# A change to a kernel

A Trainium2 kernel in raw Bass. Each change is traced through the code before it is run; then its result is given, and at the end why.

## The inputs

The reference program's inputs, by name, type and shape:

~~~text
r_dense_features: float32 [512, 128]
ids: int32 [512, 26]
tbl_0: float32 [1000, 128]
tbl_1: float32 [1000, 128]
tbl_2: float32 [12500, 128]
tbl_3: float32 [125000, 128]
tbl_4: float32 [1000, 128]
tbl_5: float32 [1250, 128]
tbl_6: float32 [12500, 128]
tbl_7: float32 [1000, 128]
tbl_8: float32 [12500, 128]
tbl_9: float32 [12500, 128]
tbl_10: float32 [1250, 128]
tbl_11: float32 [12500, 128]
tbl_12: float32 [1000, 128]
tbl_13: float32 [1250, 128]
tbl_14: float32 [1250, 128]
tbl_15: float32 [1000, 128]
tbl_16: float32 [1000, 128]
tbl_17: float32 [12500, 128]
tbl_18: float32 [12500, 128]
tbl_19: float32 [1250, 128]
tbl_20: float32 [1250, 128]
tbl_21: float32 [12500, 128]
tbl_22: float32 [1250, 128]
tbl_23: float32 [1000, 128]
tbl_24: float32 [1000, 128]
tbl_25: float32 [1250, 128]
W_top1: float32 [479, 512]
b_top1: float32 [512]
W_top2: float32 [512, 256]
b_top2: float32 [256]
W_top3: float32 [256, 1]
~~~

## The kernel

This version passes the check below.

~~~python
import concourse.bass as bass
from concourse import mybir
from contextlib import ExitStack
P = 128
D = 128
TILES = 4
NF = 27
SLOTS = (NF - 1) // 2
NPAIR = NF * SLOTS
ZC = 3
ZP = NPAIR // ZC
H1, H2 = 512, 256
N1, N2 = H1 // P, H2 // P
QUADS = 4
QG = P // QUADS
HALVES = 2
GH = QG // HALVES
TR = 125
ROWS = [1000, 1000, 12500, 125000, 1000, 1250, 12500, 1000, 12500, 12500, 1250, 12500, 1000, 1250,
        1250, 1000, 1000, 12500, 12500, 1250, 1250, 12500, 1250, 1000, 1000, 1250]
N_ONEHOT = 10
ONEHOT = sorted(range(len(ROWS)), key=lambda f: ROWS[f])[:N_ONEHOT]
GATHERED = [f for f in range(len(ROWS)) if f not in ONEHOT]
ORDER = [0] + [1 + f for f in ONEHOT + GATHERED]
GRP = 4
GROUPS = [GATHERED[i:i + GRP] for i in range(0, len(GATHERED), GRP)]
KMAX = max(ROWS[f] for f in ONEHOT) // TR
KH = KMAX // 2
TB = 3
RING = 2
OHB = 4
C_ID = 0
C_ROW = C_ID + P
C_NEG = C_ROW + 18
C_FAR = C_NEG + 18
C_LAST = C_FAR + SLOTS
C_END = C_LAST + SLOTS
def row_at(k, row, base):
    at = base + (0 if k == 8 else 8) + row
    return slice(at, at + 1)
def partner(k, i):
    if i == k:
        return NF - 1
    return k if k < i <= k + SLOTS else k + SLOTS
def build(nc, dense, ids, ids_rows, tables, consts, w1z, w1d, b1, w2, b2, w3, z_dram, out):
    f32, f32r, i32 = mybir.dt.float32, mybir.dt.float32r, mybir.dt.int32
    ALU, ACT = mybir.AluOpType, mybir.ActivationFunctionType
    steps, early = [("dense",)], N_ONEHOT - len(GROUPS)
    for j in range(N_ONEHOT):
        steps.append(("onehot", j))
        if j >= early:
            steps.append(("group", 0, j - early))
    steps.append(("gram", 0))
    for t in range(1, TILES):
        steps += [("group", t, g) for g in range(len(GROUPS))] + [("gram", t), ("mlp", t - 1)]
    steps.append(("mlp", TILES - 1))
    moves = [s for s in steps if s[0] in ("dense", "onehot", "group")]
    by_dve = [n for n, s in enumerate(moves) if s[0] == "group" and s[2] % 2 == 0]
    with ExitStack() as ctx:
        def sb(name, shape, dt=f32):
            return ctx.enter_context(nc.sbuf_tensor(name, shape, dt))
        def sem(name):
            return ctx.enter_context(nc.semaphore(name))
        ids_sb = sb("ids_sb", [P, TILES, len(ROWS)], i32)
        const_sb = sb("const_sb", [P, C_END])
        dense_sb = sb("dense_sb", [P, TILES, D])
        dense_t = sb("dense_t", [D, TILES, P])
        emb = sb("emb", [P, TILES, len(GATHERED), D])
        cols = sb("cols", [D, TILES, P, NF])
        ids_row = sb("ids_row", [P, TB, TILES * P], i32)
        table = sb("table", [TR, TB, KMAX, D])
        table_hi = sb("table_hi", [TR, 2, KMAX, D], f32r)
        table_lo = sb("table_lo", [TR, 2, KMAX, D], f32r)
        onehot = sb("onehot", [TR, OHB, KH, TILES * P], f32r)
        distance = sb("distance", [TR, 2, TILES * P])
        z = sb("z", [P, 2, SLOTS, QG])
        zt = sb("zt", [P, 2, ZC, P])
        w1z_sb = sb("w1z_sb", [P, ZC, H1])
        w1d_sb = sb("w1d_sb", [D, H1])
        w2_sb = sb("w2_sb", [P, N1, H2])
        b2_sb = sb("b2_sb", [P, N2])
        w3_sb = sb("w3_sb", [P, N2])
        h1 = sb("h1", [P, N1, P])
        h2 = sb("h2", [P, N2, P])
        y_sb = sb("y_sb", [P, TILES])
        def bank(name):
            return ctx.enter_context(nc.psum_tensor(name, [P, 512], f32))
        ring = [bank(f"ring{i}") for i in range(RING)]
        gram = [bank(f"gram{i}") for i in range(HALVES)]
        h1_ps = [bank(f"h1_ps{i}") for i in range(2)]
        h2_ps = [bank(f"h2_ps{i}") for i in range(N2)]
        ident = const_sb[:, C_ID:C_ID + P]
        s_ids, s_const, s_dense, s_w1, s_w2 = map(sem, ("s_ids", "s_const", "s_dense", "s_w1", "s_w2"))
        s_gather = [[sem(f"s_gather{t}_{g}") for g in range(len(GROUPS))] for t in range(TILES)]
        s_table = [sem(f"s_table{i}") for i in range(TB)]
        s_idrow = [sem(f"s_idrow{i}") for i in range(TB)]
        s_hi, s_lo, s_oh = sem("s_hi"), sem("s_lo"), sem("s_oh")
        s_dist, s_oha = sem("s_dist"), sem("s_oha")
        s_ohused = sem("s_ohused")
        s_full = sem("s_full")
        s_act, s_dve = sem("s_act"), sem("s_dve")
        s_clear = sem("s_clear")
        s_ones = sem("s_ones")
        s_gram = sem("s_gram")
        s_near, s_far, s_z = sem("s_near"), sem("s_far"), sem("s_z")
        s_store = [sem(f"s_store{i}") for i in range(2)]
        s_zt = [sem(f"s_zt{i}") for i in range(2)]
        s_h1m, s_h1 = sem("s_h1m"), sem("s_h1")
        s_h1d = sem("s_h1d")
        s_h2m, s_h2, s_h2d = sem("s_h2m"), sem("s_h2"), sem("s_h2d")
        s_ym, s_y, s_out = sem("s_ym"), sem("s_y"), sem("s_out")
        def empties(n):
            if n in by_dve:
                return s_dve, by_dve.index(n) + 1
            return s_act, n + 1 - len([m for m in by_dve if m < n])
        def filled(n):
            if moves[n][0] == "onehot":
                return s_ohused, 2 * (moves[n][1] + 1)
            return s_full, len([m for m in moves[:n + 1] if m[0] != "onehot"])
        def ktiles(j):
            return ROWS[ONEHOT[j]] // TR
        def column_out(n):
            s = moves[n]
            if s[0] == "group":
                at = 1 + N_ONEHOT + GRP * s[2]
                return cols[:, s[1], :, at:at + len(GROUPS[s[2]])].rearrange("d p f -> d f p")
            return cols[:, :, :, 0 if s[0] == "dense" else 1 + s[1]]
        def column_in(n):
            s = moves[n]
            if s[0] == "group":
                k = len(GROUPS[s[2]])
                return ring[n % RING][:, 0:k * P].rearrange("d (f p) -> d f p", p=P)
            return ring[n % RING][:, :].rearrange("d (t p) -> d t p", p=P)
        def z_rows(t):
            return z_dram[t].rearrange("(k i) (q g) -> q i k g", i=NF, q=QUADS)
        block = ctx.enter_context(nc.Block())
        @block.sync
        def _(sp):
            def load_table(j):
                k = ktiles(j)
                if j >= TB:
                    sp.wait_ge(s_lo, j - TB + 1)
                    sp.wait_ge(s_oh, 2 * (j - TB + 1))
                    sp.wait_ge(s_oha, 2 * (j - TB + 1))
                sp.dma_start(ids_row[:, j % TB, :],
                             ids_rows[ONEHOT[j]:ONEHOT[j] + 1, :].to_broadcast([P, TILES * P])
                             ).then_inc(s_idrow[j % TB], 16)
                rows = tables[ONEHOT[j]].rearrange("(p k) d -> p k d", k=k)
                for a, b in ((0, TR // 16 * 16), (TR // 16 * 16, TR)):
                    sp.dma_start(table[a:b, j % TB, 0:k, :], rows[a:b]).then_inc(s_table[j % TB], 16)
            for j in range(N_ONEHOT // 2):
                load_table(j)
            sp.dma_start(w1z_sb[0:ZP, :, :], w1z).then_inc(s_w1, 16)
            sp.dma_start(w1z_sb[ZP:ZP + 1, 0, :], b1).then_inc(s_w1, 16)
            sp.dma_start(w1d_sb[:], w1d).then_inc(s_w1, 16)
            sp.dma_start(w2_sb[:], w2.rearrange("(k p) n -> p k n", p=P)).then_inc(s_w2, 16)
            sp.dma_start(b2_sb[:], b2).then_inc(s_w2, 16)
            sp.dma_start(w3_sb[:], w3).then_inc(s_w2, 16)
            for j in range(N_ONEHOT // 2, N_ONEHOT):
                load_table(j)
            sp.wait_ge(s_ones, 1)
            for t in range(TILES):
                sp.wait_ge(s_z, HALVES * (t + 1))
                for q in (range(QUADS) if t < TILES - 1 else range(QUADS // 2)):
                    sp.dma_start(z_rows(t)[q], z[32 * q:32 * q + NF, t % 2]).then_inc(s_store[t % 2], 16)
                sp.wait_ge(s_store[t % 2], 16 * QUADS * (t // 2 + 1))
                if t >= 2:
                    sp.wait_ge(s_h1m, 2 * (t - 1))
                sp.dma_start(zt[0:ZP, t % 2], z_dram[t].rearrange("(c p) b -> p c b", p=ZP)
                             ).then_inc(s_zt[t % 2], 16)
            sp.wait_ge(s_y, TILES)
            sp.dma_start(out.rearrange("(p t) o -> p (t o)", t=TILES), y_sb[:]).then_inc(s_out, 16)
            sp.wait_ge(s_out, 16)
        @block.gpsimd
        def _(pool):
            pool.wait_ge(s_ids, 16)
            for t in range(TILES):
                for n, f in enumerate(GATHERED):
                    nc.gpsimd.indirect_dma_start(
                        emb[:, t, n, :], None, tables[f],
                        bass.IndirectOffsetOnAxis(ap=ids_sb[:, t, f:f + 1], axis=0),
                    ).then_inc(s_gather[t][n // GRP], 16)
        @block.tensor
        def _(pe):
            n = 0
            def claim():
                if n >= RING:
                    pe.wait_ge(*empties(n - RING))
            pe.wait_ge(s_const, 16)
            for s in steps:
                if s[0] == "dense":
                    pe.wait_ge(s_dense, 16)
                    for t in range(TILES):
                        last = nc.tensor.transpose(ring[0][:, t * P:(t + 1) * P], dense_sb[:, t, :], ident)
                    last.then_inc(s_full, 1)
                    n += 1
                elif s[0] == "onehot":
                    j, k = s[1], ktiles(s[1])
                    claim()
                    pe.wait_ge(s_hi, j + 1)
                    pe.wait_ge(s_lo, j + 1)
                    for half in range(2):
                        pe.wait_ge(s_oh, 2 * j + half + 1)
                        for c in range(k // 2):
                            if c == k // 2 - 1:
                                pe.wait_ge(s_oha, 2 * j + half + 1)
                            row = half * (k // 2) + c
                            for part in (table_hi, table_lo):
                                last = nc.tensor.matmul(
                                    ring[n % RING][:, :], part[:, j % 2, row, :],
                                    onehot[:, (2 * j + half) % OHB, c, :],
                                    start=(row == 0 and part is table_hi),
                                    stop=(row == k - 1 and part is table_lo))
                        if half == 0:
                            last.then_inc(s_ohused, 1)
                    last.then_inc(s_ohused, 1)
                    n += 1
                elif s[0] == "group":
                    _, t, g = s
                    claim()
                    pe.wait_ge(s_gather[t][g], 16 * len(GROUPS[g]))
                    for i in range(len(GROUPS[g])):
                        last = nc.tensor.transpose(ring[n % RING][:, i * P:(i + 1) * P],
                                                   emb[:, t, GRP * g + i, :], ident)
                    last.then_inc(s_full, 1)
                    n += 1
                elif s[0] == "gram":
                    t = s[1]
                    at = max(m for m in range(len(moves)) if moves[m][:2] == ("group", t))
                    for engine in (True, False):
                        pe.wait_ge(*empties(max(m for m in range(at + 1) if (m in by_dve) == engine)))
                    if t == 0:
                        pe.wait_ge(s_clear, 1)
                    for half in range(HALVES):
                        if t:
                            pe.wait_ge(s_z, HALVES * (t - 1) + half + 1)
                        for g in range(GH):
                            for q in range(QUADS):
                                x = cols[:, t, QG * q + GH * half + g, :]
                                last = nc.tensor.matmul(
                                    gram[half][32 * q:32 * q + NF, NF * g:NF * (g + 1)], x, x,
                                    start=True, stop=True, tile_position=(0, 32 * q))
                        last.then_inc(s_gram, 1)
                else:
                    t = s[1]
                    if t == 0:
                        pe.wait_ge(s_w1, 48)
                        pe.wait_ge(s_w2, 48)
                    if t:
                        pe.wait_ge(s_h1, t)
                        pe.wait_ge(s_h1d, t)
                    for m in range(N1):
                        o = h1_ps[m // 2][:, (m % 2) * P:(m % 2 + 1) * P]
                        nc.tensor.matmul(o, w1d_sb[:, m * P:(m + 1) * P], dense_t[:, t, :],
                                         start=(m % 2 == 0), stop=False, skip_group_check=True)
                    pe.wait_ge(s_zt[t % 2], 16 * (t // 2 + 1))
                    for m in range(N1):
                        o = h1_ps[m // 2][:, (m % 2) * P:(m % 2 + 1) * P]
                        for c in range(ZC):
                            k = ZP + 1 if c == 0 else ZP
                            last = nc.tensor.matmul(o, w1z_sb[0:k, c, m * P:(m + 1) * P],
                                                    zt[0:k, t % 2, c, :], start=False,
                                                    stop=(c == ZC - 1), skip_group_check=True)
                        if m % 2:
                            last.then_inc(s_h1m, 1)
                    for m in range(N2):
                        if m == 0 and t:
                            pe.wait_ge(s_h2, t)
                            pe.wait_ge(s_h2d, t)
                            pe.wait_ge(s_y, t)
                        for c in range(N1):
                            if m == 0 and c == 0:
                                pe.wait_ge(s_h1, t + 1)
                            if m == 0 and c == 2:
                                pe.wait_ge(s_h1d, t + 1)
                            last = nc.tensor.matmul(h2_ps[m][:, 0:P], w2_sb[:, c, m * P:(m + 1) * P],
                                                    h1[:, c, :], start=(c == 0), stop=(c == N1 - 1))
                        last.then_inc(s_h2m, 1)
                    for m in range(N2):
                        pe.wait_ge(*((s_h2, t + 1) if m == 0 else (s_h2d, t + 1)))
                        last = nc.tensor.matmul(h2_ps[0][:, P:P + 1], h2[:, m, :], w3_sb[:, m:m + 1],
                                                start=(m == 0), stop=(m == N2 - 1))
                    last.then_inc(s_ym, 1)
        @block.scalar
        def _(act):
            act.dma_start(ids_sb[:], ids).then_inc(s_ids, 16)
            act.dma_start(const_sb[:], consts).then_inc(s_const, 16)
            act.dma_start(dense_sb[:], dense.rearrange("(p t) d -> p t d", t=TILES)).then_inc(s_dense, 16)
            def share(j):
                k = ktiles(j)
                act.wait_ge(s_idrow[j % TB], 16 * (j // TB + 1))
                if j:
                    act.wait_ge(s_oha, 2 * j)
                for half in range(2):
                    row = (half + 1) * (k // 2) - 1
                    nc.scalar.activation(distance[:, half, :], ids_row[0:TR, j % TB, :], ACT.Abs,
                                         bias=const_sb[0:TR, row_at(k, row, C_NEG)]).then_inc(s_dist, 1)
                for half in range(2):
                    h = 2 * j + half
                    if h >= OHB:
                        act.wait_ge(s_ohused, h - OHB + 1)
                    act.wait_ge(s_dist, h + 1)
                    nc.scalar.activation(onehot[:, h % OHB, k // 2 - 1, :], distance[:, half, :], ACT.Relu,
                                         bias=1.0, scale=-1.0).then_inc(s_oha, 1)
            def part_hi(j):
                act.wait_ge(s_table[j % TB], 32 * (j // TB + 1))
                if j >= 2:
                    act.wait_ge(s_ohused, 2 * (j - 1))
                nc.scalar.activation(table_hi[:, j % 2, 0:ktiles(j), :], table[:, j % TB, 0:ktiles(j), :],
                                     ACT.Copy).then_inc(s_hi, 1)
            part_hi(0)
            act.wait_ge(s_const, 16)
            share(0)
            n = 0
            for s in steps:
                if s in moves:
                    if s[0] == "dense":
                        act.wait_ge(s_full, n + 1)
                        nc.scalar.activation(dense_t[:], column_in(n), ACT.Copy)
                    if s[0] == "onehot" and s[1] + 1 < N_ONEHOT:
                        part_hi(s[1] + 1)
                        share(s[1] + 1)
                    if n not in by_dve:
                        act.wait_ge(*filled(n))
                        nc.scalar.activation(column_out(n), column_in(n), ACT.Copy).then_inc(s_act, 1)
                    n += 1
                elif s == ("gram", TILES - 1):
                    act.wait_ge(s_z, HALVES * TILES)
                    for q in range(QUADS // 2, QUADS):
                        act.dma_start(z_rows(s[1])[q], z[32 * q:32 * q + NF, s[1] % 2]).then_inc(s_store[s[1] % 2], 16)
                elif s[0] == "mlp":
                    t = s[1]
                    act.wait_ge(s_h1m, 2 * t + 1)
                    if t:
                        act.wait_ge(s_h2m, N2 * t)
                    nc.scalar.activation(h1[:, 0:2, :], h1_ps[0][:, 0:2 * P].rearrange("p (m b) -> p m b", b=P),
                                         ACT.Relu).then_inc(s_h1, 1)
                    act.wait_ge(s_h2m, N2 * t + 1)
                    if t:
                        act.wait_ge(s_ym, t)
                    nc.scalar.activation(h2[:, 0, :], h2_ps[0][:, 0:P], ACT.Relu,
                                         bias=b2_sb[:, 0:1]).then_inc(s_h2, 1)
        @block.vector
        def _(dve):
            for half in range(HALVES):
                last = nc.vector.memset(gram[half][:, :], 0.0)
            last.then_inc(s_clear, 1)
            nc.vector.memset(zt[96:P, :, :, :], 1.0).then_inc(s_ones, 1)
            dve.wait_ge(s_const, 16)
            def prepare(j):
                k = ktiles(j)
                dve.wait_ge(s_table[j % TB], 32 * (j // TB + 1))
                dve.wait_ge(s_hi, j + 1)
                if j >= 2:
                    dve.wait_ge(s_ohused, 2 * (j - 1))
                nc.vector.tensor_tensor(table_lo[:, j % 2, 0:k, :], table[:, j % TB, 0:k, :],
                                        table_hi[:, j % 2, 0:k, :].bitcast(f32),
                                        ALU.subtract).then_inc(s_lo, 1)
                dve.wait_ge(s_idrow[j % TB], 16 * (j // TB + 1))
                for half in range(2):
                    h = 2 * j + half
                    if h >= OHB:
                        dve.wait_ge(s_ohused, h - OHB + 1)
                    for c in range(k // 2 - 1):
                        row = half * (k // 2) + c
                        last = nc.vector.tensor_scalar(
                            onehot[:, h % OHB, c, :], ids_row[0:TR, j % TB, :],
                            const_sb[0:TR, row_at(k, row, C_ROW)], None, ALU.is_equal)
                    last.then_inc(s_oh, 1)
            prepare(0)
            n = 0
            for s in steps:
                if s[0] == "onehot" and s[1] + 1 < N_ONEHOT:
                    prepare(s[1] + 1)
                if s in moves:
                    if n in by_dve:
                        dve.wait_ge(*filled(n))
                        nc.vector.tensor_copy(column_out(n), column_in(n)).then_inc(s_dve, 1)
                    n += 1
                elif s[0] == "gram":
                    t = s[1]
                    if t >= 2:
                        dve.wait_ge(s_store[t % 2], 16 * QUADS * (t // 2))
                    for half in range(HALVES):
                        dve.wait_ge(s_gram, HALVES * t + half + 1)
                        g = gram[half][:, 0:GH * NF].rearrange("p (g j) -> p j g", j=NF)
                        o = z[:, t % 2, :, GH * half:GH * (half + 1)]
                        nc.vector.tensor_copy(o, g[:, 0:SLOTS, :]).then_inc(s_near, 1)
                        dve.wait_ge(s_near, HALVES * t + half + 1)
                        nc.vector.copy_predicated(
                            o, const_sb[:, C_FAR:C_FAR + SLOTS].bitcast(i32).unsqueeze(2).to_broadcast([P, SLOTS, GH]),
                            g[:, SLOTS:2 * SLOTS, :]).then_inc(s_far, 1)
                        dve.wait_ge(s_far, HALVES * t + half + 1)
                        nc.vector.copy_predicated(
                            o, const_sb[:, C_LAST:C_LAST + SLOTS].bitcast(i32).unsqueeze(2).to_broadcast([P, SLOTS, GH]),
                            g[:, NF - 1:NF, :].to_broadcast([P, SLOTS, GH])).then_inc(s_z, 1)
                elif s[0] == "mlp":
                    t = s[1]
                    dve.wait_ge(s_h1m, 2 * t + 2)
                    if t:
                        dve.wait_ge(s_h2m, N2 * t)
                    nc.vector.tensor_scalar(h1[:, 2:4, :], h1_ps[1][:, 0:2 * P].rearrange("p (m b) -> p m b", b=P),
                                            0.0, None, ALU.max).then_inc(s_h1d, 1)
                    dve.wait_ge(s_h2m, N2 * t + 2)
                    if t:
                        dve.wait_ge(s_ym, t)
                    nc.vector.tensor_scalar(h2[:, 1, :], h2_ps[1][:, 0:P], b2_sb[:, 1:2], 0.0,
                                            ALU.add, ALU.max).then_inc(s_h2d, 1)
                    dve.wait_ge(s_ym, t + 1)
                    nc.vector.tensor_copy(y_sb[:, t:t + 1], h2_ps[0][:, P:P + 1]).then_inc(s_y, 1)
def kernel(**inputs):
    import numpy as np
    import concourse.bacc as bacc
    from concourse.bass_utils import run_bass_kernel_spmd
    nc = bacc.Bacc("TRN2", target_bir_lowering=False, num_devices=1)
    arrays = {}
    def given(name, a):
        arrays[name] = a = np.ascontiguousarray(a)
        return nc.dram_tensor(name, a.shape, mybir.dt.from_np(a.dtype), kind="ExternalInput").ap()
    ids = np.asarray(inputs["ids"]).reshape(P, TILES, len(ROWS))
    w1 = np.asarray(inputs["W_top1"])
    iu, ju = np.triu_indices(NF, k=1)
    row_of = {(int(a), int(b)): r for r, (a, b) in enumerate(zip(iu, ju))}
    pair_rows = []
    consts = np.zeros((P, C_END), np.float32)
    consts[:, C_ID:C_ID + P] = np.eye(P)
    rows = np.concatenate([np.arange(P * k).reshape(P, k) for k in (8, 10)], axis=1)
    consts[:, C_ROW:C_ROW + 18] = rows
    consts[:, C_NEG:C_NEG + 18] = -rows
    for k in range(SLOTS):
        for i in range(NF):
            j = partner(k, i)
            a, b = sorted((ORDER[i], ORDER[j]))
            pair_rows.append(row_of[a, b])
            at = {k: None, k + SLOTS: C_FAR, NF - 1: C_LAST}[j] if i != k else C_LAST
            if at is not None:
                consts[i::32, at + k] = 1.0
    args = [
        given("dense", inputs["r_dense_features"]),
        given("ids", ids),
        given("ids_rows", ids.transpose(2, 1, 0).reshape(len(ROWS), TILES * P)),
        [given(f"tbl_{f}", inputs[f"tbl_{f}"]) for f in range(len(ROWS))],
        given("consts", consts),
        given("w1z", w1[pair_rows].reshape(ZC, ZP, H1).transpose(1, 0, 2)),
        given("w1d", w1[NPAIR:]),
        given("b1", np.asarray(inputs["b_top1"]).reshape(1, H1)),
        given("w2", inputs["W_top2"]),
        given("b2", np.asarray(inputs["b_top2"]).reshape(N2, P).T),
        given("w3", np.asarray(inputs["W_top3"]).reshape(N2, P).T),
        nc.dram_tensor("z_dram", (TILES, NPAIR, P), mybir.dt.float32, kind="Internal").ap(),
        nc.dram_tensor("y", (TILES * P, 1), mybir.dt.float32, kind="ExternalOutput").ap(),
    ]
    build(nc, *args)
    r = run_bass_kernel_spmd(nc, [arrays], core_ids=[0])
    return r.results[0]["y"]
~~~

## The check

Each version is built for the chip and then run in the instruction-level simulator with its race detector on. The run must end, and the outputs must be finite and agree with the reference within bounds. A version can fail by a data race, a semaphore race, a deadlock, NaN or inf, wrong values, a read of memory that it has not written, or a refusal by the build. The simulator fills memory that was never written with NaN and refuses most reads of bytes that still belong to an earlier tile.

## Change 1, to the kernel above

~~~diff
--- before.py
+++ after.py
@@ -28,6 +28,7 @@
 KH = KMAX // 2
 TB = 3
 RING = 2
+GATHERS_PER_TABLE, GATHERS_AHEAD = 3.3, 4
 OHB = 4
 C_ID = 0
 C_ROW = C_ID + P
@@ -45,15 +46,38 @@
 def build(nc, dense, ids, ids_rows, tables, consts, w1z, w1d, b1, w2, b2, w3, z_dram, out):
     f32, f32r, i32 = mybir.dt.float32, mybir.dt.float32r, mybir.dt.int32
     ALU, ACT = mybir.AluOpType, mybir.ActivationFunctionType
-    steps, early = [("dense",)], N_ONEHOT - len(GROUPS)
+    groups = [("group", t, g) for t in range(TILES) for g in range(len(GROUPS))]
+    steps = [("dense",)]
     for j in range(N_ONEHOT):
         steps.append(("onehot", j))
-        if j >= early:
-            steps.append(("group", 0, j - early))
-    steps.append(("gram", 0))
-    for t in range(1, TILES):
-        steps += [("group", t, g) for g in range(len(GROUPS))] + [("gram", t), ("mlp", t - 1)]
-    steps.append(("mlp", TILES - 1))
+        while (groups[0][1] * len(GATHERED) + (groups[0][2] + 1) * GRP
+               <= GATHERS_AHEAD + GATHERS_PER_TABLE * (j + 1)):
+            steps.append(groups.pop(0))
+    def take(t, n):
+        while n and groups and groups[0][1] <= t:
+            steps.append(groups.pop(0))
+            n -= 1
+    take(0, GRP)
+    steps.append(("gram", 0, 0))
+    take(1, 1)
+    steps.append(("gram", 0, 1))
+    take(1, NF)
+    steps.append(("gram", 1, 0))
+    take(2, 1)
+    steps.append(("gram", 1, 1))
+    take(2, 1)
+    steps.append(("mlp1", 0))
+    take(2, 1)
+    steps.append(("mlp2", 0))
+    take(2, 1)
+    steps += [("mlp1", 1), ("mlp3", 0)]
+    take(2, NF)
+    steps += [("mlp2", 1), ("gram", 2, 0), ("mlp3", 1)]
+    take(3, 1)
+    steps.append(("gram", 2, 1))
+    take(3, NF)
+    steps += [("gram", 3, 0), ("gram", 3, 1), ("mlp1", 2), ("mlp2", 2), ("mlp3", 2)]
+    steps += [("mlp1", 3), ("mlp2", 3), ("mlp3", 3)]
     moves = [s for s in steps if s[0] in ("dense", "onehot", "group")]
     by_dve = [n for n, s in enumerate(moves) if s[0] == "group" and s[2] % 2 == 0]
     with ExitStack() as ctx:
@@ -225,23 +249,23 @@
                     last.then_inc(s_full, 1)
                     n += 1
                 elif s[0] == "gram":
-                    t = s[1]
-                    at = max(m for m in range(len(moves)) if moves[m][:2] == ("group", t))
-                    for engine in (True, False):
-                        pe.wait_ge(*empties(max(m for m in range(at + 1) if (m in by_dve) == engine)))
+                    _, t, half = s
+                    if half == 0:
+                        at = moves.index(("group", t, len(GROUPS) - 1))
+                        for engine in (True, False):
+                            pe.wait_ge(*empties(max(m for m in range(at + 1) if (m in by_dve) == engine)))
                     if t == 0:
                         pe.wait_ge(s_clear, 1)
-                    for half in range(HALVES):
-                        if t:
-                            pe.wait_ge(s_z, HALVES * (t - 1) + half + 1)
-                        for g in range(GH):
-                            for q in range(QUADS):
-                                x = cols[:, t, QG * q + GH * half + g, :]
-                                last = nc.tensor.matmul(
-                                    gram[half][32 * q:32 * q + NF, NF * g:NF * (g + 1)], x, x,
-                                    start=True, stop=True, tile_position=(0, 32 * q))
-                        last.then_inc(s_gram, 1)
-                else:
+                    else:
+                        pe.wait_ge(s_z, HALVES * (t - 1) + half + 1)
+                    for g in range(GH):
+                        for q in range(QUADS):
+                            x = cols[:, t, QG * q + GH * half + g, :]
+                            last = nc.tensor.matmul(
+                                gram[half][32 * q:32 * q + NF, NF * g:NF * (g + 1)], x, x,
+                                start=True, stop=True, tile_position=(0, 32 * q))
+                    last.then_inc(s_gram, 1)
+                elif s[0] == "mlp1":
                     t = s[1]
                     if t == 0:
                         pe.wait_ge(s_w1, 48)
@@ -263,6 +287,8 @@
                                                     stop=(c == ZC - 1), skip_group_check=True)
                         if m % 2:
                             last.then_inc(s_h1m, 1)
+                elif s[0] == "mlp2":
+                    t = s[1]
                     for m in range(N2):
                         if m == 0 and t:
                             pe.wait_ge(s_h2, t)
@@ -276,6 +302,8 @@
                             last = nc.tensor.matmul(h2_ps[m][:, 0:P], w2_sb[:, c, m * P:(m + 1) * P],
                                                     h1[:, c, :], start=(c == 0), stop=(c == N1 - 1))
                         last.then_inc(s_h2m, 1)
+                else:
+                    t = s[1]
                     for m in range(N2):
                         pe.wait_ge(*((s_h2, t + 1) if m == 0 else (s_h2d, t + 1)))
                         last = nc.tensor.matmul(h2_ps[0][:, P:P + 1], h2[:, m, :], w3_sb[:, m:m + 1],
@@ -324,17 +352,19 @@
                         act.wait_ge(*filled(n))
                         nc.scalar.activation(column_out(n), column_in(n), ACT.Copy).then_inc(s_act, 1)
                     n += 1
-                elif s == ("gram", TILES - 1):
+                elif s == ("gram", TILES - 1, HALVES - 1):
                     act.wait_ge(s_z, HALVES * TILES)
                     for q in range(QUADS // 2, QUADS):
                         act.dma_start(z_rows(s[1])[q], z[32 * q:32 * q + NF, s[1] % 2]).then_inc(s_store[s[1] % 2], 16)
-                elif s[0] == "mlp":
+                elif s[0] == "mlp1":
                     t = s[1]
                     act.wait_ge(s_h1m, 2 * t + 1)
                     if t:
                         act.wait_ge(s_h2m, N2 * t)
                     nc.scalar.activation(h1[:, 0:2, :], h1_ps[0][:, 0:2 * P].rearrange("p (m b) -> p m b", b=P),
                                          ACT.Relu).then_inc(s_h1, 1)
+                elif s[0] == "mlp2":
+                    t = s[1]
                     act.wait_ge(s_h2m, N2 * t + 1)
                     if t:
                         act.wait_ge(s_ym, t)
@@ -378,34 +408,36 @@
                         nc.vector.tensor_copy(column_out(n), column_in(n)).then_inc(s_dve, 1)
                     n += 1
                 elif s[0] == "gram":
-                    t = s[1]
+                    _, t, half = s
                     if t >= 2:
                         dve.wait_ge(s_store[t % 2], 16 * QUADS * (t // 2))
-                    for half in range(HALVES):
-                        dve.wait_ge(s_gram, HALVES * t + half + 1)
-                        g = gram[half][:, 0:GH * NF].rearrange("p (g j) -> p j g", j=NF)
-                        o = z[:, t % 2, :, GH * half:GH * (half + 1)]
-                        nc.vector.tensor_copy(o, g[:, 0:SLOTS, :]).then_inc(s_near, 1)
-                        dve.wait_ge(s_near, HALVES * t + half + 1)
-                        nc.vector.copy_predicated(
-                            o, const_sb[:, C_FAR:C_FAR + SLOTS].bitcast(i32).unsqueeze(2).to_broadcast([P, SLOTS, GH]),
-                            g[:, SLOTS:2 * SLOTS, :]).then_inc(s_far, 1)
-                        dve.wait_ge(s_far, HALVES * t + half + 1)
-                        nc.vector.copy_predicated(
-                            o, const_sb[:, C_LAST:C_LAST + SLOTS].bitcast(i32).unsqueeze(2).to_broadcast([P, SLOTS, GH]),
-                            g[:, NF - 1:NF, :].to_broadcast([P, SLOTS, GH])).then_inc(s_z, 1)
-                elif s[0] == "mlp":
+                    dve.wait_ge(s_gram, HALVES * t + half + 1)
+                    g = gram[half][:, 0:GH * NF].rearrange("p (g j) -> p j g", j=NF)
+                    o = z[:, t % 2, :, GH * half:GH * (half + 1)]
+                    far, last = (const_sb[:, c:c + SLOTS].bitcast(i32).unsqueeze(2).to_broadcast([P, SLOTS, GH])
+                                 for c in (C_FAR, C_LAST))
+                    nc.vector.tensor_copy(o, g[:, 0:SLOTS, :]).then_inc(s_near, 1)
+                    dve.wait_ge(s_near, HALVES * t + half + 1)
+                    nc.vector.copy_predicated(o, far, g[:, SLOTS:2 * SLOTS, :]).then_inc(s_far, 1)
+                    dve.wait_ge(s_far, HALVES * t + half + 1)
+                    nc.vector.copy_predicated(o, last, g[:, NF - 1:NF, :].to_broadcast([P, SLOTS, GH])
+                                              ).then_inc(s_z, 1)
+                elif s[0] == "mlp1":
                     t = s[1]
                     dve.wait_ge(s_h1m, 2 * t + 2)
                     if t:
                         dve.wait_ge(s_h2m, N2 * t)
                     nc.vector.tensor_scalar(h1[:, 2:4, :], h1_ps[1][:, 0:2 * P].rearrange("p (m b) -> p m b", b=P),
                                             0.0, None, ALU.max).then_inc(s_h1d, 1)
+                elif s[0] == "mlp2":
+                    t = s[1]
                     dve.wait_ge(s_h2m, N2 * t + 2)
                     if t:
                         dve.wait_ge(s_ym, t)
                     nc.vector.tensor_scalar(h2[:, 1, :], h2_ps[1][:, 0:P], b2_sb[:, 1:2], 0.0,
                                             ALU.add, ALU.max).then_inc(s_h2d, 1)
+                elif s[0] == "mlp3":
+                    t = s[1]
                     dve.wait_ge(s_ym, t + 1)
                     nc.vector.tensor_copy(y_sb[:, t:t + 1], h2_ps[0][:, P:P + 1]).then_inc(s_y, 1)
 def kernel(**inputs):
~~~

### Trace

1. The diff in order.
- Constants `GATHERS_PER_TABLE, GATHERS_AHEAD = 3.3, 4` are added.
- `steps` is rebuilt: groups are spread among the one-hot steps, gram becomes `("gram", t, half)`, and mlp becomes mlp1, mlp2 and mlp3. `moves`, `by_dve`, `ring` slots and all `empties`/`filled` counts follow from it.
- PE gram: one half per step, `at` from `moves.index(...)`, waits on `s_act`/`s_dve`, `s_clear` and `s_z`. It reads `cols` and writes `gram[half]`.
- PE mlp is cut in three: `h1_ps`, `h2_ps`, `s_h1m`, `s_h2m`, `s_ym`.
- ACT: the final stores are keyed to `("gram", 3, 1)`, and mlp is cut in two.
- DVE: gram per half with masks `far` and `last`, and mlp cut in three.

2. The list is run by hand. There are 16 gathered features and four groups per tile. The condition is `16t + 4(g+1) <= 4 + 3.3(j+1)`. The limits for j=0..9 are 7.3, 10.6, 13.9, 17.2, 20.5, 23.8, 27.1, 30.4, 33.7 and 37.0. The groups released are 4, 8, 12, 16, 20, none, 24, 28, 32 and 36. Thus tile 0 is complete after one-hot 3, tile 1 after one-hot 8, and (2,0) follows one-hot 9.

3. The move numbers are dense 0; oh0 1; (0,0) 2; oh1 3; (0,1) 4; oh2 5; (0,2) 6; oh3 7; (0,3) 8; oh4 9; (1,0) 10; oh5 11; oh6 12; (1,1) 13; oh7 14; (1,2) 15; oh8 16; (1,3) 17; oh9 18; (2,0) 19; (2,1) to (2,3) 20 to 22; tile 3 is 23 to 26. `by_dve` is 2, 6, 10, 15, 19, 21, 23, 25. All 16 groups are placed once.

4. The tail is gram00, gram01, gram10, (2,1), gram11, (2,2), mlp1-0, (2,3), mlp2-0, mlp1-1, mlp3-0, mlp2-1, gram20, mlp3-1, (3,0), gram21, (3,1) to (3,3), gram30, gram31, then mlp for tiles 2 and 3. `take(0, GRP)` adds nothing.

5. Do the ring claims still hold? PE claims move n with `pe.wait_ge(*empties(n - RING))`. Move 19 waits for move 17, which is `s_act` >= 17+1-4 = 14. Move 20 waits for move 18, `s_act` >= 15. Move 21 waits for move 19, `s_dve` >= 5. Each engine walks moves in list order, so the counts name the right copy, and slot reuse is ordered.

6. Does gram00 wait for every column that it reads? It reads `cols[:, t, QG * q + GH * half + g, :]`, all 27 features. Columns 1 to 10 come from the one-hot moves, and `column_out` for one-hot 9 is `cols[:, :, :, 10]`, every tile. Its writer is ACT at move 18, raising `s_act` to 15.

7. The gram00 waits: `at = moves.index(("group", 0, 3))` = 8. The largest DVE move up to 8 is 6, giving `s_dve` >= 2. The largest ACT move is 8, giving `s_act` >= 9-2 = 7. Then comes `s_clear` >= 1. In the old list (0,3) followed one-hot 9, so the same rule covered all ten one-hots. Now moves 9, 11, 12, 14, 16 and 18 lie past `at`.

8. Could earlier PE waits cover them? PE has already claimed move 19, so `s_act` >= 14 has been met: moves 9 to 17 on ACT are covered, one-hots 4 to 8 among them. Move 18 needs 15. Between one-hot 9's matmuls and gram00 PE has only the claim of 19, `s_gather[2][0]` >= 64, and gram00's own waits from step 7. The gather semaphore is raised by the gpsimd queue, whose only own wait is `s_ids`; it says nothing of ACT.

9. Does something order ACT's copy the other way? ACT's `filled(18)` waits for `s_ohused` >= 20, raised by one-hot 9's last matmul, so the copy starts after that matmul and runs beside PE's transposes of (2,0) and then gram00. The Trainium skill's architecture page says engines run in parallel and meet only through semaphores. The write of column 10 and gram00's reads of it are unordered. gram01 and gram10 come before the claim of move 20 too. gram01 waits only for `s_clear`; gram10 adds `at` = 17, `s_act` >= 14, and `s_z` >= 1. They share the fault. The finding stands: a write and a read of the same SBUF bytes with no edge. If the copy came late, the read would also see unwritten bytes.

10. Later grams: gram11 follows the claim of 20, which gives `s_act` >= 15. gram20 has `at` 22, gram30 has `at` 26. These are covered.

11. mlp reordering: mlp1-1 writes `h1_ps` after `s_h1` >= 1 and `s_h1d` >= 1. ACT and DVE overwrite `h1` only after `s_h2m` >= 2, which mlp2-0 raises before mlp1-1 on PE. mlp3-0 uses `h2_ps[0]` after `s_h2` reaches 1, and its second matmul waits for `s_h2d` >= 1; mlp2-1 waits for `s_y` >= 1, which DVE raises after mlp1-1, already issued by PE. No cycle.

12. z and zt: tile 1's load needs `s_z` >= 4, and DVE's gram11 precedes mlp1-0. SP's tile 2 zt load needs `s_h1m` >= 2 from mlp1-0, and gram30's DVE copy needs `s_store[1]` >= 64 from tile 1. ACT's last stores follow `s_z` >= 8, before mlp1-2. All are satisfiable. The DVE name `last` is only a mask AP in that branch, and is reassigned in `prepare` before use.

13. Forecast: no hang appears in the new order. The fault certain to be present in the dependency graph is ACT's copy of one-hot 9 against the first gram matmuls. NaN from an unwritten column depends on timing, while the missing order does not, so a data race is expected to be reported first.

Verdict before the run: it fails with a data race (chance of passing: 4 in 100).

### Result

The version read memory that it had not written, or went out of bounds.

~~~text
RuntimeError: Attempt to read data for sbuf tensor cols (id: 11) accessed memory that's partially uninitialized
~~~

## Trying a fix

Steps 6 to 9 found this fault. The unwritten part of `cols` is column 10, which ACT copies at move 18. `("gram", 0, 0)` takes `at` = 8 and so waits only for `s_act` >= 7, not 15. `at` must also reach the last one-hot move.

~~~diff
--- before.py
+++ after.py
@@ -252,5 +252,5 @@
                     _, t, half = s
                     if half == 0:
-                        at = moves.index(("group", t, len(GROUPS) - 1))
+                        at = max(moves.index(m) for m in (("onehot", N_ONEHOT - 1), ("group", t, len(GROUPS) - 1)))
                         for engine in (True, False):
                             pe.wait_ge(*empties(max(m for m in range(at + 1) if (m in by_dve) == engine)))
~~~

For tiles 0 and 1 `at` becomes 18, giving `s_dve` >= 4 and `s_act` >= 15, so column 10 is written before any gram reads it. ACT's copy needs only `s_ohused` >= 20, already issued by PE, and move 15 on DVE comes earlier, so no cycle arises. Tiles 2 and 3 keep 22 and 26. The remaining risk is a fault in the split mlp order, where the recounted waits hold. Chance of passing: 93 in 100.

The patched version passed the check.

The run confirms the cure: the unwritten read is gone and the check passes; the patched version was not run on a chip. The patch raises the first gram's wait to `s_act` >= 15. Its `s_dve` >= 4 adds no order, since PE's claim of move 17 already needs it. Given up is only the unsafe overlap of ACT's column 10 copy with the first gram steps; the new step order stays whole.

## Why change 1 failed

No wait that PE met before the reads of the first three gram steps counted ACT's copy of column 10: the highest was `s_act` >= 14, and that copy is the 15th. The Trainium skill's architecture page says that engines synchronize only through semaphores, so a chip could read stale bytes too (not run). Before the change, (0,3) was move 14 and the last one-hot move 13, so a wait derived from the group's position covered the one-hot columns as well.

The trace in hindsight. Steps 2 to 9 reach the cause, and their move numbers and semaphore values recount correctly. Step 13 went wrong in the ranking: "NaN from an unwritten column depends on timing, while the missing order does not, so a data race is expected to be reported first." That assumed, unchecked, that the race report precedes the memory check, and it weighed NaN but not the failure that the check lists for a read of unwritten memory, though step 9 had written: "the read would also see unwritten bytes".

The printed code made the unwritten read a likely report as well. The column has one writer, so no older data lies there, and PE's only work between the last one-hot and the gram is four transposes after a claim and a gather wait, both of which may already be met. The code does not print which check reports first, but it does show that the read could fail by itself.

One reason in step 12 is false: `last` in `prepare` is a local name of that function, so it does not reassign the mask AP. The name is harmless all the same. No second fault was named, and the run of the patched version showed none.

To carry over. When a step list is reordered and a wait is derived from one producer's position in it, check that wait, together with the waits that the reader has already met, against every producer of the bytes read. If an uncovered producer is their first writer, weigh a read of unwritten memory as well as a race report.
